# A change to a kernel

A Trainium2 kernel in raw Bass for eight cores. Each change is traced through the code before it is run; then its result is given, and at the end why.

## The inputs

The reference program's inputs, by name, type and shape, before any split over the cores:

~~~text
x: float32 [4, 256, 128]
ctx_768: float32 [4, 256, 96]
L0_xattn_ln1_g: float32 [128]
L0_xattn_ln1_b: float32 [128]
L0_xattn_ln2_g: float32 [128]
L0_xattn_ln2_b: float32 [128]
L0_xattn_ln3_g: float32 [128]
L0_xattn_ln3_b: float32 [128]
L0_xattn_sa_wq: float32 [128, 1024]
L0_xattn_sa_wk: float32 [128, 1024]
L0_xattn_sa_wv: float32 [128, 1024]
L0_xattn_sa_wo: float32 [1024, 128]
L0_xattn_sa_bo: float32 [128]
L0_xattn_ca_wq: float32 [128, 1024]
L0_xattn_ca_wk: float32 [96, 1024]
L0_xattn_ca_wv: float32 [96, 1024]
L0_xattn_ca_wo: float32 [1024, 128]
L0_xattn_ca_bo: float32 [128]
L0_xattn_ff_w1: float32 [128, 1024]
L0_xattn_ff_b1: float32 [1024]
L0_xattn_ff_w2: float32 [512, 128]
L0_xattn_ff_b2: float32 [128]
L1_xattn_ln1_g: float32 [128]
L1_xattn_ln1_b: float32 [128]
L1_xattn_ln2_g: float32 [128]
L1_xattn_ln2_b: float32 [128]
L1_xattn_ln3_g: float32 [128]
L1_xattn_ln3_b: float32 [128]
L1_xattn_sa_wq: float32 [128, 128]
L1_xattn_sa_bq: float32 [128]
L1_xattn_sa_wk: float32 [128, 128]
L1_xattn_sa_bk: float32 [128]
L1_xattn_sa_wv: float32 [128, 128]
L1_xattn_sa_bv: float32 [128]
L1_xattn_sa_wo: float32 [128, 128]
L1_xattn_sa_bo: float32 [128]
L1_xattn_ca_wq: float32 [128, 128]
L1_xattn_ca_bq: float32 [128]
L1_xattn_ca_wk: float32 [128, 96]
L1_xattn_ca_bk: float32 [128]
L1_xattn_ca_wv: float32 [128, 96]
L1_xattn_ca_bv: float32 [128]
L1_xattn_ca_wo: float32 [128, 128]
L1_xattn_ca_bo: float32 [128]
L1_xattn_mlp_w1: float32 [512, 128]
L1_xattn_mlp_b1: float32 [512]
L1_xattn_mlp_w2: float32 [128, 512]
L1_xattn_mlp_b2: float32 [128]
~~~

## The kernel

This version passes the check below. Parts that the changes do not touch are left out, as marked.

~~~python
from contextlib import ExitStack
import numpy as np
import concourse.bass as bass
from concourse import mybir
F32 = mybir.dt.float32
F32R = mybir.dt.float32r
ACT = mybir.ActivationFunctionType
ALU = mybir.AluOpType
AX = mybir.AxisListType
CORES = 8
P = 128
BATCHES, S, D, DC = 4, 256, 128, 96
OWN = S * BATCHES // CORES
HEADS = 16
HD0 = 64
SLOT = 32
DF = 512
TT = S // P
EPS = 1e-5
SCALE0, SCALE1 = 64 ** -0.5, 8 ** -0.5
UNITS = [(0, 0, 0), (0, 0, 1), (0, 1, 0), (0, 1, 1), (1, 0, 0), (1, 1, 0)]
BLOCKS = 8
LAST_GATE, LAST_UP = ("gate", 0, TT - 1), ("up", 0, TT - 1)
LN_G, LN_B = 0, 6
FF_B1 = 12
MLP_B1 = 20
MASK = 24
N_COLS = 26
ORDER = {
    "pe": """
        warm00 warm00 warm00 warm00 warm00 warm00 warm00 warm00 ln00 ctx10 warm00 ln01 v12 q00 k00 q01 S00 k01 S01 q02 v00 S02
        k02 S03 v01 T00 v02 q03 S04 k03 S05 k12 T01 T02 S06 v03 S07 T03 T04 k10 S10 PV00 T05 k11 S11 k13 PV01 S12 T06 S13 T07
        PV02 o00 S14 S15 T10 PV03 o01 S16 T11 T12 o02 o03 T13 PV10 v13 PV11 T14 ln10 v10 S17 q20 q21 T15 T16 o10 o11 PV12 S20
        T17 S21 o12 PV13 S22 S23 T20 o13 T21 v11 S24 S25 T22 PV20 ln11 S26 T23 S27 T24 q30 q31 PV21 T25 S30 S31 o20 PV22 S32 S33
        T26 T27 o21 o22 T30 S34 S35 T31 PV23 S36 T32 S37 T33 PV30 T34 T35 o23 PV31 T36 T37 PV32 o30 o31 PV33 ln20 o32 vbias00
        o33 gate00 up00 down00 ln21 warm00 gate01 up01 warm00 warm00 warm00 ln30 down01 k41 k40 q41 ln31 q40 k42 k43 S40 v41 v40
        S41 k50 S42 T40 S43 T41 k51 S44 v50 S45 T42 PV40 T43 S46 R40 vbias01 S47 T44 T45 R41 PV41 R42 T46 T47 PV42 R43 o40 PV43
        o41 o42 o43 warm00 warm00 warm00 warm00 ln40 q50 q51 S50 warm00 warm00 warm00 warm00 S51 S52 T50 S53 T51 R50 S54 T52
        PV50 S55 T53 R51 S56 T54 o50 PV51 S57 T55 o51 T56 R52 warm00 warm00 T57 PV52 warm00 R53 PV53 o52 o53 warm00 warm00
        warm00 warm00 warm00 ln50 up10 warm00 up11 warm00 down10
    """,
    "act": """
        wsplit00 ctx10 wsplit01 v12 wsplit02 q00 k00 q01 wsplit03 k01 S00 q02 S01 v00 k02 S02 v01 S03 v02 q03 k03 S04 k12 S05
        T01 v03 S06 T03 k10 S07 S10 T05 PV00 k11 k13 S11 PV01 S12 T07 S13 PV02 S14 PV03 T11 T13 PV10 v13 S15 S16 PV11 v10 S17
        q21 T15 q20 PV12 T17 S20 S21 PV13 S22 S23 v11 T21 S24 S25 PV20 S26 T23 q30 q31 S27 PV21 T25 S30 S31 PV22 S32 S33 T27 S34
        S35 PV23 T31 S36 T33 S37 PV30 T35 PV31 T37 PV32 PV33 gate00 gate01 k41 k40 q40 q41 k42 k43 v41 S40 S41 v40 k50 S42 S43
        k51 v50 S44 S45 R40 T43 S46 S47 R41 R42 T47 R43 q50 q51 S50 S51 S52 R50 S53 S54 T53 S55 R51 S56 S57 R52 T57 R53 up10
        up11
    """,
    "dve": """
        stat00 stat01 z00 wsplit00 z01 ln00 ctx10 ln01 wsplit01 q00 k00 q01 S00 k01 S01 N00 q02 N01 S02 k02 S03 N02 T00 N03 q03
        S04 k03 S05 N04 k12 T02 N05 S06 S07 scale10 N06 k10 S10 N07 N10 T04 scale11 S11 k11 k13 N11 S12 S13 N12 N13 T06 S14 S15
        N14 T10 T12 add00 S16 stat10 z10 N15 T14 ln10 N16 S17 N17 T16 q20 S20 S21 N20 N21 S22 q21 S23 N22 T20 add10 stat11 S24
        z11 N23 S25 T22 N24 S26 ln11 S27 T24 N25 N26 q30 q31 N27 S30 S31 S32 N30 N31 S33 T26 N32 T30 S34 N33 S35 N34 S36 N35 T32
        S37 N36 N37 T34 T36 add20 stat20 z20 ln20 vbias00 add30 stat21 z21 up00 ln21 down00 stat30 z30 up01 ln30 down01 stat31
        k41 z31 k40 ln31 q41 q40 k42 k43 S40 S41 R40 S42 T40 S43 k50 T41 R41 S44 S45 k51 T42 S46 R42 PV40 vbias01 S47 T44 T45
        R43 PV41 T46 PV42 PV43 add40 stat40 z40 ln40 q50 q51 S50 S51 S52 R50 T50 S53 T51 S54 R51 T52 S55 PV50 S56 T54 R52 PV51
        S57 T55 T56 R53 PV52 PV53 add50 stat50 z50 ln50 down10
    """,
# ... lines 60 to 65 left out
def orders():
    return {engine: [(word[:-2], int(word[-2]), int(word[-1])) for word in words.split()] for engine, words in ORDER.items()}
def splitter(j):
    return "dve" if j < 2 else "pool"
def copier(g):
    if g >= 4 * BLOCKS:
        return "act" if g % 4 == 3 else "dve"
    return "act" if g % 2 else "dve"
def normer(g):
    return "dve" if g >= 4 * BLOCKS - 2 else "pool"
def signals_of(task):
    kind, u, i = task
# ... lines 78 to 89 left out
        engine = normer(BLOCKS * u + i)
        return [("rd_ready", "dve", 1), ("normed_" + engine, engine, 1)]
    if kind in ("q", "k"):
        return [("side_ready", "pe", 1)] + ([("qk_hi", "act", 1), ("qk_lo", "dve", 1)] if u < 4 else [("qk1_low", "act", 1), ("qk1_ready", "dve", 1)])
    if kind == "S":
        return [("scores_ready", "pe", 1), ("max_done", "dve", 1), ("probs_ready", "act", 1)]
    if kind == "PV":
# ... lines 97 to 111 left out
def slots_of(task):
    kind, u, i = task
    half = i % 2
    return (2 * half, 2 * half + 1), S if (kind, u) == ("k", 5) else P
SIDE = ("ln", "ctx", "q", "k", "v", "vbias", "gate", "up", "down", "R")
def is_side(task):
    return task[0] in SIDE and task != LAST_GATE and not (task[0] == "q" and task[1] >= 4)
def release_of(task):
    kind, u, _ = task
    if kind in ("q", "k"):
        return "qk_lo" if u < 4 else "qk1_ready"
    if kind == "up":
        return "act0_ready" if u == 0 else "act1_ready"
    return {"ln": "h32_ready", "ctx": "c_hi_ready", "v": "v_ready", "vbias": "bias_ready", "gate": "gelu", "down": "x_ready", "R": "r_ready"}[kind]
class Counts:
    def __init__(self, order):
        self.at, self.total, self.bank, self.before = {}, {}, {}, {}
# ... lines 129 to 135 left out
        for n, task in enumerate(sides):
            self.bank[task] = n % 2
            self.before[task] = sides[n - 2] if n >= 2 else None
        for kind in ("PV", "o"):
# ... lines 140 to 142 left out
def block_task(kind, g):
    u, b = divmod(g, BLOCKS)
    return (kind, u, b // 2 if kind in ("PV", "R") else b)
def two_before(u, i):
    n = 4 * (u - 4) + i - 2
    return None if n < 0 else (4 + n // 4, n % 4)
def heads_of(u, b):
    return (4 * (b // 2) + b % 2, 4 * (b // 2) + 2 + b % 2) if u < 4 else (2 * b, 2 * b + 1)
def build(nc, x_in, ctx_in, wqk_sa, wq_ca, wk_ca, wv0_sa, wv0_ca, wo0, w1_0, w2_0,
          wqk1_sa, wq1_ca, wk1_ca, wv1_sa, wv1_ca, wo1, w1_1, w2_1, cols_in, qk_bias_in, rows_in, vcols_in, ident_in, out):
    order = orders()
    counts = Counts(order)
    with ExitStack() as ctx:
        def sb(name, shape, dt=F32):
            return ctx.enter_context(nc.sbuf_tensor(name, shape, dt))
# ... lines 158 to 164 left out
        wqk1_sas = sb("wqk1_sa_s", [P, 2, 512])
        wq1_cas, wk1_cas = sb("wq1_ca_s", [P, 512]), sb("wk1_ca_s", [DC, 512])
# ... lines 167 to 170 left out
        cols = sb("cols", [P, N_COLS])
        rows = sb("rows", [P, 6, D])
        vcols = sb("vcols", [P, 2, 4, P])
        ident = sb("ident", [P, P])
        half_neg = sb("half_neg", [P, TT])
        qk_bias = sb("qk_bias", [P, 2 * P + 2 * S])
        ones, unread = sb("ones", [P, P]), sb("unread", [P, 1])
        X = sb("x_res", [P, TT, D])
        stats, mv = sb("stats", [P, TT, 6]), sb("mv", [P, TT, 2])
# ... lines 180 to 184 left out
        C = sb("ctx_tokens", [P, TT, DC])
        c32 = sb("c32", [DC, S])
        c_hi, c_lo = sb("c_hi", [DC, S], F32R), sb("c_lo", [DC, S], F32R)
        q_hi, q_lo, k_hi, k_lo = ([sb(f"{x}_{part}{c}", [P, 8, S], F32R) for c in range(2)] for x in "qk" for part in ("hi", "lo"))
        V0 = [sb(f"v0_{c}", [P, TT, 1024]) for c in range(2)]
        q1 = q_lo[0][:, 4:6, :].rearrange("p a b -> p (a b)").rearrange("p (c q) -> p c q", c=4)
        k1 = [q_lo[0][:, 0:4, :], k_lo[0][:, 0:4, :]]
# ... lines 192 to 198 left out
        neg_max = sb("neg_max", [P, 4, 2])
        den, rd = sb("den", [P, 4, 2]), sb("rd", [P, 4, 2])
        rd_wide, r_rows = sb("rd_wide", [P, 2, 4, SLOT]), sb("r_rows", [P, 2, P])
        gate = sb("gate", [P, 4, P])
        hidden = sb("hidden", [P, 4, P])
        banks = [ctx.enter_context(nc.psum_tensor(f"bank{i}", [P, 512], F32)) for i in range(8)]
        score_bank = banks[0:2]
        t_bank = banks[2:4]
# ... lines 207 to 209 left out
        sem = lambda name: ctx.enter_context(nc.semaphore(name))
        side_ready, scores_ready, t_ready, pv_done, o_part = (
            sem("side_ready"), sem("scores_ready"), sem("t_ready"), sem("pv_done"), sem("o_part"))
# ... lines 213 to 217 left out
        q_scaled = sem("q_scaled")
        qk_hi, qk_lo, qk1_low, qk1_ready, v_ready = sem("qk_hi"), sem("qk_lo"), sem("qk1_low"), sem("qk1_ready"), sem("v_ready")
# ... lines 220 to 224 left out
        gelu, act0_ready, act1_ready = sem("gelu"), sem("act0_ready"), sem("act1_ready")
# ... lines 226 to 228 left out
            qk1_low, qk1_ready, v_ready, max_done, probs_ready, rd_ready, normed_pool, normed_dve, t_copied_act, t_copied_dve,
            o_copied, x_ready, bias_ready, gelu, act0_ready, act1_ready, q_scaled, rd_spread, r_ready, o_scaled)}
        assert set(counts.total) == set(sems)
        consts_set, ones_set, qk_bias_loaded = sem("consts_set"), sem("ones_set"), sem("qk_bias_loaded")
        x_loaded, consts_loaded, rows_loaded, ctx_loaded = sem("x_loaded"), sem("consts_loaded"), sem("rows_loaded"), sem("ctx_loaded")
        wqk_loaded = [sem(f"wqk_sa{j}_loaded") for j in range(4)]
        wk_ca_loaded, wk_ca_hi_loaded, wq_ca_loaded = sem("wk_ca_loaded"), sem("wk_ca_hi_loaded"), sem("wq_ca_loaded")
# ... lines 236 to 247 left out
        def full(t):
            return t[tuple(slice(None) for _ in t.shape)]
        def nth(signal, *task):
            return counts.at[signal.name, task]
        def x_update(n, tt):
            return ("down", 0, tt) if n == 3 else ("add", UNITS.index({1: (0, 0, tt), 2: (0, 1, tt), 4: (1, 0, 0), 5: (1, 1, 0)}[n]), 0)
        def h_of(n, tt):
            return (h_ff if n % 3 == 2 else h32)[:, tt * P:(tt + 1) * P]
        def t_copied(g):
            return sems["t_copied_" + copier(g)]
        def out_of_pv(u):
            return o_copied if u < 4 else o_scaled
        def bank_of(task):
            return side_bank[counts.bank[task]] if is_side(task) else t_bank[task[2]]
        def lows_of(task):
            w = len(slots_of(task)[0]) * slots_of(task)[1]
            return qk1_lows[:, counts.bank[task], 0:w] if is_side(task) else o_un[:, 4 + 2 * task[2]:6 + 2 * task[2], :].rearrange("p a b -> p (a b)")
        def w_lo_ready(j):
            return sems["w_lo_" + splitter(j)]
        def len_of(task):
            return 4 if task[1] >= 2 else 2
        def part_of(task, low):
            kind, u, i = task
            n = len_of(task)
            cross = int(u in (1, 2, 3))
            dst = ((q_hi, q_lo) if kind == "q" else (k_hi, k_lo))[low][cross]
            tokens = slice(0, S) if u < 2 else slice(UNITS[u][2] * P, (UNITS[u][2] + 1) * P)
            return dst[:, n * i:n * (i + 1), tokens]
        with nc.Block() as block:
            @block.sync
            def _(sp):
                sp.dma_start(X[:, :, :], x_in.rearrange("(t p) d -> p t d", p=P)).then_inc(x_loaded, 16)
                sp.dma_start(full(ident), ident_in).then_inc(consts_loaded, 16)
                sp.dma_start(C[:, :, :], ctx_in.rearrange("(t p) d -> p t d", p=P)).then_inc(ctx_loaded, 16)
                sp.dma_start(full(wv0[1]), wv0_ca).then_inc(w_loaded["wv0c"], 16)
                for j in range(1, 4):
                    sp.dma_start(wqk_f[:, j, :, :], wqk_sa[:, j, :, :]).then_inc(wqk_loaded[j], 16)
                sp.dma_start(full(wv0[0]), wv0_sa).then_inc(w_loaded["wv0"], 16)
                sp.dma_start(full(rows), rows_in).then_inc(rows_loaded, 16)
                sp.dma_start(wk_ca_f, wk_ca).then_inc(wk_ca_loaded, 16)
                sp.dma_start(full(wq_ca_s), wq_ca).then_inc(wq_ca_loaded, 16)
                for n in range(4):
                    sp.dma_start(qk_bias[SLOT * n:SLOT * n + 2, :], qk_bias_in[n, :, :]).then_inc(qk_bias_loaded, 16)
                for k in ("wo0", "kv1c", "vb", "ff0", "qkv1", "ff1"):
                    for dst, src in weights[k]:
                        sp.dma_start(full(dst), src).then_inc(w_loaded[k], 16)
                sp.wait_ge(x_ready, nth(x_ready, "down", 1, 0))
                sp.dma_start(out, X[:, 0, :]).then_inc(stored, 16)
                sp.wait_ge(stored, 16)
            @block.gpsimd
            def _(pool):
                nc.gpsimd.memset(half_neg[:, :], -0.5).then_inc(consts_set, 1)
                nc.gpsimd.memset(V1[0][:, :, :, :], 0.0).then_inc(consts_set, 1)
                pool.wait_ge(consts_set, 2)
                for task in order["pool"]:
                    kind, u, i = task
                    if kind == "stat":
                        pool.wait_ge(var_eps, nth(var_eps, *task))
                        nc.gpsimd.tensor_tensor(rstd[:, i:i + 1], ve[:, i:i + 1], half_neg[:, 0:1], ALU.pow).then_inc(rstd_ready, 1)
                        if (u, i) == (0, TT - 1):
                            pool.dma_start(full(wk_ca_hi), wk_ca).then_inc(wk_ca_hi_loaded, 16)
                    elif kind == "z":
                        pool.wait_ge(z_ready, nth(z_ready, *task))
                        if u == 0:
                            pool.wait_ge(rows_loaded, 16)
                        if u in (3, 4):
                            pool.wait_ge(bias_ready, nth(bias_ready, "vbias", 0, u - 3))
                        nc.gpsimd.tensor_tensor(X[:, i, :], X[:, i, :], rows[:, u, :], ALU.add).then_inc(x_bias, 1)
                    elif kind == "wsplit" and u == 0:
                        pool.wait_ge(w_hi_ready, nth(w_hi_ready, *task))
                        nc.gpsimd.tensor_tensor(wqk_lo[:, i, :, :], wqk_f[:, i, :, :], wqk_hi[:, i, :, :].bitcast(F32), ALU.subtract).then_inc(w_lo_pool, 1)
                    elif kind == "wsplit" and u == 1:
                        pool.wait_ge(wk_ca_loaded, 16)
                        pool.wait_ge(wk_ca_hi_loaded, 16)
                        cs = slice(i * 512, (i + 1) * 512)
                        nc.gpsimd.tensor_tensor(wk_ca_lo[:, cs], wk_ca_f[:, cs], wk_ca_hi[:, cs].bitcast(F32), ALU.subtract).then_inc(ca_lo_ready, 1)
                        if i == 1:
                            pool.wait_ge(ca_lo_ready, nth(ca_lo_ready, *task))
                            nc.gpsimd.memset(V1[1][:, :, :, :], 0.0).then_inc(consts_set, 1)
                    elif kind == "N":
                        g = BLOCKS * u + i
                        pool.wait_ge(rd_ready, nth(rd_ready, *task))
                        nc.gpsimd.tensor_tensor(probs[:, g % 4, :, :], probs[:, g % 4, :, :], rd[:, g % 4, :].unsqueeze(2).to_broadcast([P, 2, S]),
                                                ALU.mult).then_inc(normed_pool, 1)
                    elif kind == "R":
                        slot = (BLOCKS * u + 2 * i) % 4
                        pool.wait_ge(rd_ready, nth(rd_ready, *task))
                        if two_before(u, i):
                            pool.wait_ge(side_ready, nth(side_ready, "R", *two_before(u, i)))
                        nc.gpsimd.tensor_copy(rd_wide[:, i % 2, :, :], rd[:, slot:slot + 2, :].rearrange("p a b -> p (a b)").unsqueeze(2)
                                              .to_broadcast([P, 4, SLOT])).then_inc(rd_spread, 1)
            @block.tensor
            def _(pe):
                mm = nc.tensor.matmul
                def side(task):
                    before = counts.before[task]
                    if before is not None:
                        freed = sems[release_of(before)]
                        pe.wait_ge(freed, nth(freed, *before))
                    return side_bank[counts.bank[task]]
                def split_product(o, w_h, w_l, a_h, a_l):
                    mm(o, w_h, a_h, start=True, stop=False)
                    mm(o, w_h, a_l, start=False, stop=False)
                    return mm(o, w_l, a_h, start=False, stop=True)
                blocks_scored = 0
                for task in order["pe"]:
# ... lines 354 to 398 left out
                    elif kind in ("q", "k"):
                        b = side(task) if is_side(task) else bank_of(task)
                        n, tt, which = 3 + UNITS[u][1], i // 2, "qk".index(kind)
                        cs, w = slots_of(task)
                        row = SLOT * (2 * UNITS[u][1] + which)
                        if kind == "q":
                            pe.wait_ge(q_scaled, nth(q_scaled, "scale", 1, u - 4))
                            if (u, i) == (4, LAST_GATE[2]):
                                pe.wait_ge(gelu, nth(gelu, *LAST_GATE))
                            g = BLOCKS * u - 2 + i
                            pe.wait_ge(t_copied(g), nth(t_copied(g), *block_task("T", g)))
                        pe.wait_ge(qk_bias_loaded, 64)
                        half = cs[0] // 2
                        mm(b[:, 0:2 * w], qk_bias[row:row + 2, half * P:(half + 1) * P], qk_bias[row:row + 2, 2 * P + S - w:2 * P + S + w],
                           start=True, stop=False, tile_position=(row, 0))
                        if (kind, u) == ("k", 5):
                            pe.wait_ge(w_loaded["kv1c"], 16 * len(weights["kv1c"]))
                            pe.wait_ge(c32_ready, nth(c32_ready, "ctx", 1, 0))
                            weight, tokens = wk1_cas, c32[:, :]
                        else:
                            pe.wait_ge(w_loaded["qkv1"], 16 * len(weights["qkv1"]))
                            pe.wait_ge(h32_ready, nth(h32_ready, "ln", n, tt))
                            weight, tokens = wq1_cas if u == 5 else wqk1_sas[:, which, :], h_of(n, tt)
                        for j, c in enumerate(cs):
                            last = mm(b[:, j * w:(j + 1) * w], weight[:, c * P:(c + 1) * P], tokens, start=False, stop=(j == 1))
                        last.then_inc(side_ready, 1)
                    elif kind == "v" and u < 2:
                        b = side(task)
# ... lines 427 to 558 left out
                    elif kind == "down":
                        b = side(task)
                        w = (w2_0s, w2_1s)[u]
                        act_ready = (act0_ready, act1_ready)[u]
                        for k in range(4):
                            pe.wait_ge(act_ready, nth(act_ready, "up", 0, i) - 3 + k if u == 0 else nth(act_ready, "up", 1, k // 2) - 1 + k % 2)
                            last = mm(b[:, 0:D], hidden[:, k, :], w[:, k, :], start=(k == 0), stop=(k == 3))
                        last.then_inc(side_ready, 1)
            @block.scalar
            def _(act):
                act.dma_start(wqk_f[:, 0, :, :], wqk_sa[:, 0, :, :]).then_inc(wqk_loaded[0], 16)
                act.dma_start(full(cols), cols_in).then_inc(consts_loaded, 16)
                fn = nc.scalar.activation
                for task in order["act"]:
# ... lines 573 to 578 left out
                    elif kind == "ctx":
                        act.wait_ge(side_ready, nth(side_ready, *task))
                        fn(c32[:, :], b[0:DC, 0:S], ACT.Copy).then_inc(c32_ready, 1)
                        fn(c_hi[:, :], b[0:DC, 0:S], ACT.Copy).then_inc(c_hi_ready, 1)
                    elif kind in ("q", "k") and u < 4:
                        act.wait_ge(side_ready, nth(side_ready, *task))
                        fn(part_of(task, 0), b[:, :].rearrange("p (a c) -> p a c", a=len_of(task)), ACT.Copy, scale=SCALE0 if kind == "q" else 1.0)\
                            .then_inc(qk_hi, 1)
                    elif kind in ("q", "k"):
                        act.wait_ge(side_ready, nth(side_ready, *task))
                        which = "qk".index(kind)
                        if (kind, u) == ("q", 4):
                            act.wait_ge(o_part, nth(o_part, "o", 3, 3))
                        lows = lows_of(task)
                        fn(lows.bitcast(F32R), b[:, 0:lows.shape[1]], ACT.Copy, scale=cols[:, MASK + which:MASK + which + 1]).then_inc(qk1_low, 1)
                    elif kind == "v":
                        act.wait_ge(side_ready, nth(side_ready, *task))
                        if u < 2:
                            tt, half = i % 2, i // 2
                            fn(V0[u][:, tt, half * 512:(half + 1) * 512], b[:, :], ACT.Copy).then_inc(v_ready, 1)
                        else:
                            act.wait_ge(consts_set, 3)
                            tts = slice(i, i + 1) if u == 4 else slice(0, TT)
                            n = tts.stop - tts.start
                            fn(V1[u - 4][:, tts, :, 0:8], b[:, 0:n * P].rearrange("p (t h d) -> p t h d", t=n, d=8), ACT.Copy).then_inc(v_ready, 1)
                    elif kind == "S":
                        g = BLOCKS * u + i
# ... lines 606 to 622 left out
                    elif kind == "PV":
                        act.wait_ge(pv_done, nth(pv_done, *task))
                        if u >= 1:
                            act.wait_ge(o_part, nth(o_part, "o", u - 1, i))
                        fn(o_un[:, 2 * i:2 * i + 2, :].rearrange("p a b -> p (a b)"), pv_bank[:, 0:2 * P], ACT.Copy).then_inc(o_copied, 1)
                    elif kind == "R":
                        act.wait_ge(side_ready, nth(side_ready, *task))
                        if two_before(u, i):
                            act.wait_ge(o_scaled, nth(o_scaled, "PV", *two_before(u, i)))
                        fn(r_rows[:, i % 2, :], b[:, 0:P], ACT.Copy).then_inc(r_ready, 1)
                    elif kind == "gate":
                        act.wait_ge(side_ready, nth(side_ready, *task))
                        if i == 1:
                            act.wait_ge(act0_ready, nth(act0_ready, "up", 0, 0))
                        for c in range(4):
                            k = FF_B1 + 4 + c
                            fn(gate[:, c, :], b[:, c * P:(c + 1) * P], ACT.Gelu, bias=cols[:, k:k + 1]).then_inc(gelu, 1)
                        if i == 1:
                            act.wait_ge(ones_set, 1)
                            fn(unread[:, :], ones[:, 0:1], ACT.Exp)
                    elif kind == "up":
                        act.wait_ge(side_ready, nth(side_ready, *task))
                        for j in range(2):
                            c = 2 * i + j
                            fn(hidden[:, c, :], b[:, j * P:(j + 1) * P], ACT.Gelu, bias=cols[:, MLP_B1 + c:MLP_B1 + c + 1]).then_inc(act1_ready, 1)
            @block.vector
            def _(dve):
                tt_op = nc.vector.tensor_tensor
                nc.vector.memset(ones[:, :], 1.0).then_inc(ones_set, 1)
                for task in order["dve"]:
                    kind, u, i = task
# ... lines 654 to 671 left out
                    elif kind == "ln":
# ... lines 673 to 678 left out
                        if u == 0:
# ... lines 680 to 682 left out
                            dve.wait_ge(h_hi_ready, nth(h_hi_ready, *task))
                            tt_op(lo, h, hi.bitcast(F32), ALU.subtract).then_inc(h_lo_ready, 1)
                    elif kind == "ctx":
                        dve.wait_ge(c_hi_ready, nth(c_hi_ready, *task))
                        tt_op(c_lo[:, :], c32[:, :], c_hi[:, :].bitcast(F32), ALU.subtract).then_inc(c_lo_ready, 1)
                    elif kind in ("q", "k") and u < 4:
                        dve.wait_ge(qk_hi, nth(qk_hi, *task))
                        nc.vector.scalar_tensor_tensor(part_of(task, 1), b[:, :].rearrange("p (a c) -> p a c", a=len_of(task)),
                                                       SCALE0 if kind == "q" else 1.0, part_of(task, 0).bitcast(F32), ALU.mult, ALU.subtract)\
                            .then_inc(qk_lo, 1)
                    elif kind in ("q", "k"):
                        dve.wait_ge(qk1_low, nth(qk1_low, *task))
                        cs, w = slots_of(task)
                        first = i // 2 * P if u == 4 else 0
                        dst = q1[:, cs[0]:cs[1] + 1, :] if kind == "q" else k1[u - 4][:, cs[0]:cs[1] + 1, first:first + w]
                        per_tile = lambda x: x.rearrange("p (c q) -> p c q", c=len(cs))
                        tt_op(dst, per_tile(b[:, 0:len(cs) * w]), per_tile(lows_of(task)), ALU.subtract).then_inc(qk1_ready, 1)
                    elif kind == "S":
                        g = BLOCKS * u + i
                        dve.wait_ge(scores_ready, nth(scores_ready, *task))
                        scores = score_bank[g % 2][:, :].rearrange("p (a b) -> p a b", a=2)
                        nc.vector.tensor_reduce(neg_max[:, g % 4, :], scores, AX.X, ALU.max, negate=True).then_inc(max_done, 1)
                    elif kind == "N":
                        g = BLOCKS * u + i
                        dve.wait_ge(probs_ready, nth(probs_ready, "S", u, i))
                        nc.vector.reciprocal(rd[:, g % 4, :], den[:, g % 4, :]).then_inc(rd_ready, 1)
                        if normer(g) == "dve":
                            dve.wait_ge(rd_ready, nth(rd_ready, *task))
# ... lines 711 to 738 left out
                    elif kind == "down":
                        dve.wait_ge(x_bias, nth(x_bias, "z", 3 * u + 2, i))
                        dve.wait_ge(side_ready, nth(side_ready, *task))
                        tt_op(X[:, i, :], b[:, 0:D], X[:, i, :], ALU.add).then_inc(x_ready, 1)
                    elif kind == "vbias":
                        dve.wait_ge(side_ready, nth(side_ready, *task))
                        dve.wait_ge(rows_loaded, 16)
                        tt_op(rows[:, 3 + i, :], b[:, 0:D], rows[:, 3 + i, :], ALU.add).then_inc(bias_ready, 1)
                    elif kind == "scale":
                        dve.wait_ge(w_loaded["qkv1"], 16 * len(weights["qkv1"]))
                        dve.wait_ge(qk_bias_loaded, 64)
                        row = 2 * SLOT * i
                        for x in ((wqk1_sas[:, 0, :], wq1_cas[:, :])[i], qk_bias[row:row + 2, 0:2 * P]):
                            nc.vector.tensor_scalar(x, x, SCALE1, None, ALU.mult).then_inc(q_scaled, 1)
                    elif kind == "up":
                        for c in range(4):
                            dve.wait_ge(side_ready, nth(side_ready, *task) - (task == LAST_UP and c < 2))
                            dve.wait_ge(gelu, nth(gelu, "gate", 0, i) - 3 + c)
                            k = FF_B1 + c
                            o = pv_bank[:, (c - 2) * P:(c - 1) * P] if task == LAST_UP and c >= 2 else b[:, c * P:(c + 1) * P]
                            nc.vector.scalar_tensor_tensor(hidden[:, c, :], o, cols[:, k:k + 1], gate[:, c, :],
                                                           ALU.add, ALU.mult).then_inc(act0_ready, 1)
def arrange(i):
    f = lambda name: np.asarray(i[name])
    a = {}
    q, k = (f(f"L0_xattn_sa_w{c}").reshape(D, 4, 256) for c in "qk")
    a["wqk_sa"] = np.stack([q, k], 2)
    a["wq_ca"], a["wk_ca"] = f("L0_xattn_ca_wq"), f("L0_xattn_ca_wk")
    a["wv0_sa"], a["wv0_ca"] = f("L0_xattn_sa_wv"), f("L0_xattn_ca_wv")
    a["wo0"] = np.stack([f(f"L0_xattn_{k}_wo").reshape(8, P, D) for k in ("sa", "ca")]).transpose(2, 0, 1, 3)
    a["w1_0"] = f("L0_xattn_ff_w1")
    a["w2_0"] = f("L0_xattn_ff_w2").reshape(4, P, D).transpose(1, 0, 2)
    order = [4 * r + c for c in range(4) for r in range(4)]
    in_slots = (np.arange(4) < 3)[None, :, None, None]
    slots = lambda w: np.where(in_slots, w.reshape(HEADS, 1, 8, -1)[order], np.zeros(1, w.dtype)).reshape(512, -1)
    pad = lambda w: np.concatenate([w.reshape(HEADS, 8, -1), np.zeros((HEADS, SLOT - 8, w.shape[-1] if w.ndim > 1 else 1), w.dtype)], 1).reshape(512, -1)
    q, k = [f(f"L1_xattn_sa_w{c}") for c in "qk"]
    a["wqk1_sa"] = np.stack([slots(q).T, slots(k).T], 1)
    a["wq1_ca"], a["wk1_ca"] = slots(f("L1_xattn_ca_wq")).T, slots(f("L1_xattn_ca_wk")).T
    a["wv1_sa"], a["wv1_ca"] = f("L1_xattn_sa_wv").T, f("L1_xattn_ca_wv").T
    a["wo1"] = np.stack([pad(f(f"L1_xattn_{c}_wo").T).reshape(4, P, D) for c in ("sa", "ca")]).transpose(2, 0, 1, 3)
    a["w1_1"] = f("L1_xattn_mlp_w1").T
    a["w2_1"] = f("L1_xattn_mlp_w2").T.reshape(4, P, D).transpose(1, 0, 2)
    cols = np.zeros((P, N_COLS), np.float32)
    for layer in range(2):
        for n in range(3):
            cols[:, LN_G + layer * 3 + n] = f(f"L{layer}_xattn_ln{n + 1}_g")
            cols[:, LN_B + layer * 3 + n] = f(f"L{layer}_xattn_ln{n + 1}_b")
    cols[:, FF_B1:FF_B1 + 8] = f("L0_xattn_ff_b1").reshape(8, P).T
    cols[:, MLP_B1:MLP_B1 + 4] = f("L1_xattn_mlp_b1").reshape(4, P).T
    for wi, copy in enumerate((2, 1)):
        cols[np.repeat(np.arange(16) % 4 == copy, 8), MASK + wi] = 1
    a["cols"] = cols
    biases = np.stack([slots(f(f"L1_xattn_{c}_b{w}")).reshape(2, 2, P).transpose(1, 0, 2).reshape(2, 2 * P) for c in ("sa", "ca") for w in "qk"])
    a["qk_bias"] = np.concatenate([biases, np.broadcast_to(np.repeat(np.eye(2, dtype=biases.dtype), S, axis=1), (4, 2, 2 * S))], 2)
    row_names = [f"L0_xattn_{n}" for n in ("sa_bo", "ca_bo", "ff_b2")] + [f"L1_xattn_{n}" for n in ("sa_bo", "ca_bo", "mlp_b2")]
    a["rows"] = np.broadcast_to(np.stack([f(n) for n in row_names]), (P, 6, D))
    vb = np.stack([pad(f(f"L1_xattn_{c}_bv"))[:, 0].reshape(4, P) for c in ("sa", "ca")])
    a["vcols"] = np.broadcast_to(vb.transpose(2, 0, 1)[:, :, :, None], (P, 2, 4, P))
    a["ident"] = np.eye(P, dtype=np.float32)
    return a
def kernel(**inputs):
# ... lines 801 to 806 left out
    for core in range(CORES):
        s, half = divmod(core, halves)
# ... lines 809 to 811 left out
    args = [nc.dram_tensor(k, v.shape, mybir.dt.from_np(v.dtype), kind="ExternalInput").ap() for k, v in maps[0].items()]
    out = nc.dram_tensor("out", (OWN, D), F32, kind="ExternalOutput").ap()
# ... lines 814 to 817 left out
~~~

## The check

Each version is built for the chip and then run in the instruction-level simulator with its race detector on. The run must end, and the outputs must be finite and agree with the reference within bounds. A version can fail by a data race, a semaphore race, a deadlock, NaN or inf, wrong values, a read of memory that it has not written, or a refusal by the build. The simulator fills memory that was never written with NaN and refuses most reads of bytes that still belong to an earlier tile.

## Change 1, to the kernel above

~~~diff
--- before.py
+++ after.py
@@ -25,7 +25,8 @@
 FF_B1 = 12
 MLP_B1 = 20
 MASK = 24
-N_COLS = 26
+QK_BIAS = 26
+N_COLS = 58
 ORDER = {
     "pe": """
         warm00 warm00 warm00 warm00 warm00 warm00 warm00 warm00 ln00 ctx10 warm00 ln01 v12 q00 k00 q01 S00 k01 S01 q02 v00 S02
@@ -33,8 +34,8 @@
         PV02 o00 S14 S15 T10 PV03 o01 S16 T11 T12 o02 o03 T13 PV10 v13 PV11 T14 ln10 v10 S17 q20 q21 T15 T16 o10 o11 PV12 S20
         T17 S21 o12 PV13 S22 S23 T20 o13 T21 v11 S24 S25 T22 PV20 ln11 S26 T23 S27 T24 q30 q31 PV21 T25 S30 S31 o20 PV22 S32 S33
         T26 T27 o21 o22 T30 S34 S35 T31 PV23 S36 T32 S37 T33 PV30 T34 T35 o23 PV31 T36 T37 PV32 o30 o31 PV33 ln20 o32 vbias00
-        o33 gate00 up00 down00 ln21 warm00 gate01 up01 warm00 warm00 warm00 ln30 down01 k41 k40 q41 ln31 q40 k42 k43 S40 v41 v40
-        S41 k50 S42 T40 S43 T41 k51 S44 v50 S45 T42 PV40 T43 S46 R40 vbias01 S47 T44 T45 R41 PV41 R42 T46 T47 PV42 R43 o40 PV43
+        o33 gate00 up00 ln21 gate01 up01 down00 k50 down01 k51 ln30 v50 k41 k40 vbias01 ln31 q41 q40 k42 k43 S40 v41 v40
+        S41 S42 T40 S43 T41 S44 S45 T42 PV40 T43 S46 R40 S47 T44 T45 R41 PV41 R42 T46 T47 PV42 R43 o40 PV43
         o41 o42 o43 warm00 warm00 warm00 warm00 ln40 q50 q51 S50 warm00 warm00 warm00 warm00 S51 S52 T50 S53 T51 R50 S54 T52
         PV50 S55 T53 R51 S56 T54 o50 PV51 S57 T55 o51 T56 R52 warm00 warm00 T57 PV52 warm00 R53 PV53 o52 o53 warm00 warm00
         warm00 warm00 warm00 ln50 up10 warm00 up11 warm00 down10
@@ -43,8 +44,8 @@
         wsplit00 ctx10 wsplit01 v12 wsplit02 q00 k00 q01 wsplit03 k01 S00 q02 S01 v00 k02 S02 v01 S03 v02 q03 k03 S04 k12 S05
         T01 v03 S06 T03 k10 S07 S10 T05 PV00 k11 k13 S11 PV01 S12 T07 S13 PV02 S14 PV03 T11 T13 PV10 v13 S15 S16 PV11 v10 S17
         q21 T15 q20 PV12 T17 S20 S21 PV13 S22 S23 v11 T21 S24 S25 PV20 S26 T23 q30 q31 S27 PV21 T25 S30 S31 PV22 S32 S33 T27 S34
-        S35 PV23 T31 S36 T33 S37 PV30 T35 PV31 T37 PV32 PV33 gate00 gate01 k41 k40 q40 q41 k42 k43 v41 S40 S41 v40 k50 S42 S43
-        k51 v50 S44 S45 R40 T43 S46 S47 R41 R42 T47 R43 q50 q51 S50 S51 S52 R50 S53 S54 T53 S55 R51 S56 S57 R52 T57 R53 up10
+        S35 PV23 T31 S36 T33 S37 PV30 T35 PV31 T37 PV32 PV33 gate00 gate01 k50 k51 v50 k41 k40 q41 q40 k42 k43 v41 S40 S41 v40 S42 S43
+        S44 S45 R40 T43 S46 S47 R41 R42 T47 R43 q50 q51 S50 S51 S52 R50 S53 S54 T53 S55 R51 S56 S57 R52 T57 R53 up10
         up11
     """,
     "dve": """
@@ -52,8 +53,8 @@
         S04 k03 S05 N04 k12 T02 N05 S06 S07 scale10 N06 k10 S10 N07 N10 T04 scale11 S11 k11 k13 N11 S12 S13 N12 N13 T06 S14 S15
         N14 T10 T12 add00 S16 stat10 z10 N15 T14 ln10 N16 S17 N17 T16 q20 S20 S21 N20 N21 S22 q21 S23 N22 T20 add10 stat11 S24
         z11 N23 S25 T22 N24 S26 ln11 S27 T24 N25 N26 q30 q31 N27 S30 S31 S32 N30 N31 S33 T26 N32 T30 S34 N33 S35 N34 S36 N35 T32
-        S37 N36 N37 T34 T36 add20 stat20 z20 ln20 vbias00 add30 stat21 z21 up00 ln21 down00 stat30 z30 up01 ln30 down01 stat31
-        k41 z31 k40 ln31 q41 q40 k42 k43 S40 S41 R40 S42 T40 S43 k50 T41 R41 S44 S45 k51 T42 S46 R42 PV40 vbias01 S47 T44 T45
+        S37 N36 N37 T34 T36 add20 stat20 z20 ln20 vbias00 add30 stat21 z21 ln21 up00 up01 down00 stat30 z30 k50 down01 stat31 ln30 z31 k51
+        k41 k40 vbias01 ln31 q41 q40 k42 k43 S40 S41 R40 S42 T40 S43 T41 R41 S44 S45 T42 S46 R42 PV40 S47 T44 T45
         R43 PV41 T46 PV42 PV43 add40 stat40 z40 ln40 q50 q51 S50 S51 S52 R50 T50 S53 T51 S54 R51 T52 S55 PV50 S56 T54 R52 PV51
         S57 T55 T56 R53 PV52 PV53 add50 stat50 z50 ln50 down10
     """,
@@ -90,7 +91,7 @@
         engine = normer(BLOCKS * u + i)
         return [("rd_ready", "dve", 1), ("normed_" + engine, engine, 1)]
     if kind in ("q", "k"):
-        return [("side_ready", "pe", 1)] + ([("qk_hi", "act", 1), ("qk_lo", "dve", 1)] if u < 4 else [("qk1_low", "act", 1), ("qk1_ready", "dve", 1)])
+        return [("side_ready", "pe", 1)] + ([("qk_hi", "act", 1), ("qk_lo", "dve", 1)] if u < 4 else [("qk1_low", "act", 2), ("qk1_ready", "dve", 1)])
     if kind == "S":
         return [("scores_ready", "pe", 1), ("max_done", "dve", 1), ("probs_ready", "act", 1)]
     if kind == "PV":
@@ -149,7 +150,7 @@
 def heads_of(u, b):
     return (4 * (b // 2) + b % 2, 4 * (b // 2) + 2 + b % 2) if u < 4 else (2 * b, 2 * b + 1)
 def build(nc, x_in, ctx_in, wqk_sa, wq_ca, wk_ca, wv0_sa, wv0_ca, wo0, w1_0, w2_0,
-          wqk1_sa, wq1_ca, wk1_ca, wv1_sa, wv1_ca, wo1, w1_1, w2_1, cols_in, qk_bias_in, rows_in, vcols_in, ident_in, out):
+          wqk1_sa, wq1_ca, wk1_ca, wv1_sa, wv1_ca, wo1, w1_1, w2_1, cols_in, rows_in, vcols_in, ident_in, out):
     order = orders()
     counts = Counts(order)
     with ExitStack() as ctx:
@@ -173,7 +174,6 @@
         vcols = sb("vcols", [P, 2, 4, P])
         ident = sb("ident", [P, P])
         half_neg = sb("half_neg", [P, TT])
-        qk_bias = sb("qk_bias", [P, 2 * P + 2 * S])
         ones, unread = sb("ones", [P, P]), sb("unread", [P, 1])
         X = sb("x_res", [P, TT, D])
         stats, mv = sb("stats", [P, TT, 6]), sb("mv", [P, TT, 2])
@@ -229,7 +229,7 @@
             qk1_low, qk1_ready, v_ready, max_done, probs_ready, rd_ready, normed_pool, normed_dve, t_copied_act, t_copied_dve,
             o_copied, x_ready, bias_ready, gelu, act0_ready, act1_ready, q_scaled, rd_spread, r_ready, o_scaled)}
         assert set(counts.total) == set(sems)
-        consts_set, ones_set, qk_bias_loaded = sem("consts_set"), sem("ones_set"), sem("qk_bias_loaded")
+        consts_set, ones_set = sem("consts_set"), sem("ones_set")
         x_loaded, consts_loaded, rows_loaded, ctx_loaded = sem("x_loaded"), sem("consts_loaded"), sem("rows_loaded"), sem("ctx_loaded")
         wqk_loaded = [sem(f"wqk_sa{j}_loaded") for j in range(4)]
         wk_ca_loaded, wk_ca_hi_loaded, wq_ca_loaded = sem("wk_ca_loaded"), sem("wk_ca_hi_loaded"), sem("wq_ca_loaded")
@@ -262,6 +262,10 @@
         def lows_of(task):
             w = len(slots_of(task)[0]) * slots_of(task)[1]
             return qk1_lows[:, counts.bank[task], 0:w] if is_side(task) else o_un[:, 4 + 2 * task[2]:6 + 2 * task[2], :].rearrange("p a b -> p (a b)")
+        def bias_of(task, c, masked):
+            kind, u, _ = task
+            k = QK_BIAS + 16 * UNITS[u][1] + 8 * "qk".index(kind) + 4 * masked + c
+            return cols[:, k:k + 1]
         def w_lo_ready(j):
             return sems["w_lo_" + splitter(j)]
         def len_of(task):
@@ -286,8 +290,6 @@
                 sp.dma_start(full(rows), rows_in).then_inc(rows_loaded, 16)
                 sp.dma_start(wk_ca_f, wk_ca).then_inc(wk_ca_loaded, 16)
                 sp.dma_start(full(wq_ca_s), wq_ca).then_inc(wq_ca_loaded, 16)
-                for n in range(4):
-                    sp.dma_start(qk_bias[SLOT * n:SLOT * n + 2, :], qk_bias_in[n, :, :]).then_inc(qk_bias_loaded, 16)
                 for k in ("wo0", "kv1c", "vb", "ff0", "qkv1", "ff1"):
                     for dst, src in weights[k]:
                         sp.dma_start(full(dst), src).then_inc(w_loaded[k], 16)
@@ -400,17 +402,12 @@
                         b = side(task) if is_side(task) else bank_of(task)
                         n, tt, which = 3 + UNITS[u][1], i // 2, "qk".index(kind)
                         cs, w = slots_of(task)
-                        row = SLOT * (2 * UNITS[u][1] + which)
                         if kind == "q":
                             pe.wait_ge(q_scaled, nth(q_scaled, "scale", 1, u - 4))
                             if (u, i) == (4, LAST_GATE[2]):
                                 pe.wait_ge(gelu, nth(gelu, *LAST_GATE))
                             g = BLOCKS * u - 2 + i
                             pe.wait_ge(t_copied(g), nth(t_copied(g), *block_task("T", g)))
-                        pe.wait_ge(qk_bias_loaded, 64)
-                        half = cs[0] // 2
-                        mm(b[:, 0:2 * w], qk_bias[row:row + 2, half * P:(half + 1) * P], qk_bias[row:row + 2, 2 * P + S - w:2 * P + S + w],
-                           start=True, stop=False, tile_position=(row, 0))
                         if (kind, u) == ("k", 5):
                             pe.wait_ge(w_loaded["kv1c"], 16 * len(weights["kv1c"]))
                             pe.wait_ge(c32_ready, nth(c32_ready, "ctx", 1, 0))
@@ -420,7 +417,7 @@
                             pe.wait_ge(h32_ready, nth(h32_ready, "ln", n, tt))
                             weight, tokens = wq1_cas if u == 5 else wqk1_sas[:, which, :], h_of(n, tt)
                         for j, c in enumerate(cs):
-                            last = mm(b[:, j * w:(j + 1) * w], weight[:, c * P:(c + 1) * P], tokens, start=False, stop=(j == 1))
+                            last = mm(b[:, j * w:(j + 1) * w], weight[:, c * P:(c + 1) * P], tokens, start=True, stop=True)
                         last.then_inc(side_ready, 1)
                     elif kind == "v" and u < 2:
                         b = side(task)
@@ -589,8 +586,13 @@
                         which = "qk".index(kind)
                         if (kind, u) == ("q", 4):
                             act.wait_ge(o_part, nth(o_part, "o", 3, 3))
-                        lows = lows_of(task)
-                        fn(lows.bitcast(F32R), b[:, 0:lows.shape[1]], ACT.Copy, scale=cols[:, MASK + which:MASK + which + 1]).then_inc(qk1_low, 1)
+                        act.wait_ge(consts_loaded, 32)
+                        if kind == "q":
+                            act.wait_ge(q_scaled, nth(q_scaled, "scale", 1, u - 4))
+                        lows, (cs, w) = lows_of(task).bitcast(F32R), slots_of(task)
+                        for j, c in enumerate(cs):
+                            fn(lows[:, j * w:(j + 1) * w], b[:, j * w:(j + 1) * w], ACT.Identity, scale=cols[:, MASK + which:MASK + which + 1],
+                               bias=bias_of(task, c, 1)).then_inc(qk1_low, 1)
                     elif kind == "v":
                         act.wait_ge(side_ready, nth(side_ready, *task))
                         if u < 2:
@@ -691,12 +693,14 @@
                                                        SCALE0 if kind == "q" else 1.0, part_of(task, 0).bitcast(F32), ALU.mult, ALU.subtract)\
                             .then_inc(qk_lo, 1)
                     elif kind in ("q", "k"):
-                        dve.wait_ge(qk1_low, nth(qk1_low, *task))
                         cs, w = slots_of(task)
                         first = i // 2 * P if u == 4 else 0
-                        dst = q1[:, cs[0]:cs[1] + 1, :] if kind == "q" else k1[u - 4][:, cs[0]:cs[1] + 1, first:first + w]
-                        per_tile = lambda x: x.rearrange("p (c q) -> p c q", c=len(cs))
-                        tt_op(dst, per_tile(b[:, 0:len(cs) * w]), per_tile(lows_of(task)), ALU.subtract).then_inc(qk1_ready, 1)
+                        for j, c in enumerate(cs):
+                            dst = q1[:, c, :] if kind == "q" else k1[u - 4][:, c, first:first + w]
+                            dve.wait_ge(qk1_low, nth(qk1_low, *task) - 1 + j)
+                            last = nc.vector.scalar_tensor_tensor(dst, b[:, j * w:(j + 1) * w], bias_of(task, c, 0),
+                                                                  lows_of(task)[:, j * w:(j + 1) * w], ALU.add, ALU.subtract)
+                        last.then_inc(qk1_ready, 1)
                     elif kind == "S":
                         g = BLOCKS * u + i
                         dve.wait_ge(scores_ready, nth(scores_ready, *task))
@@ -746,9 +750,9 @@
                         tt_op(rows[:, 3 + i, :], b[:, 0:D], rows[:, 3 + i, :], ALU.add).then_inc(bias_ready, 1)
                     elif kind == "scale":
                         dve.wait_ge(w_loaded["qkv1"], 16 * len(weights["qkv1"]))
-                        dve.wait_ge(qk_bias_loaded, 64)
-                        row = 2 * SLOT * i
-                        for x in ((wqk1_sas[:, 0, :], wq1_cas[:, :])[i], qk_bias[row:row + 2, 0:2 * P]):
+                        dve.wait_ge(consts_loaded, 32)
+                        k = QK_BIAS + 16 * i
+                        for x in ((wqk1_sas[:, 0, :], wq1_cas[:, :])[i], cols[:, k:k + 8]):
                             nc.vector.tensor_scalar(x, x, SCALE1, None, ALU.mult).then_inc(q_scaled, 1)
                     elif kind == "up":
                         for c in range(4):
@@ -788,9 +792,12 @@
     cols[:, MLP_B1:MLP_B1 + 4] = f("L1_xattn_mlp_b1").reshape(4, P).T
     for wi, copy in enumerate((2, 1)):
         cols[np.repeat(np.arange(16) % 4 == copy, 8), MASK + wi] = 1
+    for n, (c, w) in enumerate((c, w) for c in ("sa", "ca") for w in "qk"):
+        bias = slots(f(f"L1_xattn_{c}_b{w}")).reshape(4, P).T
+        k = QK_BIAS + 8 * n
+        cols[:, k:k + 4] = bias
+        cols[:, k + 4:k + 8] = np.where(cols[:, MASK + n % 2:MASK + n % 2 + 1] == 1, bias, np.zeros_like(bias))
     a["cols"] = cols
-    biases = np.stack([slots(f(f"L1_xattn_{c}_b{w}")).reshape(2, 2, P).transpose(1, 0, 2).reshape(2, 2 * P) for c in ("sa", "ca") for w in "qk"])
-    a["qk_bias"] = np.concatenate([biases, np.broadcast_to(np.repeat(np.eye(2, dtype=biases.dtype), S, axis=1), (4, 2, 2 * S))], 2)
     row_names = [f"L0_xattn_{n}" for n in ("sa_bo", "ca_bo", "ff_b2")] + [f"L1_xattn_{n}" for n in ("sa_bo", "ca_bo", "mlp_b2")]
     a["rows"] = np.broadcast_to(np.stack([f(n) for n in row_names]), (P, 6, D))
     vb = np.stack([pad(f(f"L1_xattn_{c}_bv"))[:, 0].reshape(4, P) for c in ("sa", "ca")])
~~~

### Trace

1. The diff, in order.
- Constants: `QK_BIAS = 26`, `N_COLS` 26 to 58; `cols` grows by 128 bytes per partition.
- `ORDER["pe"]`: `down00` moves behind `up01`; k50, k51, v50, vbias01 move earlier; six warm tasks leave this stretch.
- `ORDER["act"]`: k50, k51, v50 follow gate01; q41 precedes q40.
- `ORDER["dve"]`: `up00 ln21 down00 stat30 z30 up01` becomes `ln21 up00 up01 down00 stat30 z30 k50 down01`.
- `signals_of`: `qk1_low` counts 2 per task.
- Buffer `qk_bias`, its DMAs and its semaphore go.
- `bias_of` is new and indexes `cols`.
- PE q/k: the bias matmul goes; each half gets `start=True, stop=True`.
- ACT q/k: two `Identity` activations replace one Copy.
- DVE q/k: two `scalar_tensor_tensor` replace one subtract.
- DVE scale: `cols[:, k:k + 8]` replaces the `qk_bias` slice.
- `arrange`: fills columns 26 to 57.

2. Column indices. For q of unit 4 `bias_of` gives 26 + c and 30 + c masked. K of unit 4 gives 34 + c and 38 + c. Q of unit 5 starts at 42 and k at 50, ending at 57. `arrange` writes `k:k + 4` and `k + 4:k + 8` for n = 0..3, matching. Scale i = 0 covers 26..33 and i = 1 covers 42..49, the q columns only. The mask uses n % 2, as `which` does. This closes.

3. Who writes `cols` before these reads? The ACT DMA raises `consts_loaded` together with the ident DMA, and 32 is both in full. ACT waits for 32, and for q also for `q_scaled` at the scale task's last count. DVE k reads come behind `qk1_low`, raised after ACT's wait. This closes.

4. Matmul flags. Is a partial sum lost when the second `start=True` clears the bank's written bits? The Trainium skill's PSUM page says that only bits are cleared and data stays. Each half is one complete matmul, so nothing accumulates afterwards. For k50, w = 256 and the halves fill 0:256 and 256:512, exactly one bank. This closes.

5. Operands. DVE takes one PSUM tensor, one SBUF tensor and a [P, 1] SBUF scalar, all starting at partition 0. ACT takes scale and bias as [P, 1] columns. Both forms are legal.

6. Does the new order deadlock? Side tasks now run vbias00, gate00, up00, ln21, up01, down00, k50, down01, k51, ln30, v50, k41, k40, vbias01, ln31, k42, k43. Each waits for the release two before it.
- ln21 waits for gate00's gelu on ACT; DVE's ln21 before up00 therefore progresses.
- up01 waits for up00's `act0_ready`; down00 waits for ln21; k50 waits for up01.
- k51 waits for DVE k50, which stands before DVE ln30. v50 waits for DVE k51, which needs no v50.
- vbias01 waits for DVE k41; ln31 waits for DVE k40. ACT's k50 k51 v50 k41 k40 matches PE.
No cycle appears in the printed dependencies. The pool order is left out; the relative order of DVE's stat and z tasks is unchanged.

7. Are the low buffers reused too early? k50 and k51 have equal bank parity and share a slice of `qk1_lows`. PE starts k51 only after `qk1_ready` of k50, and ACT waits for k51's `side_ready`. This closes.

8. What protects `hidden` when down00 moves? It is one buffer, `sb("hidden", [P, 4, P])`, and both token tiles use `hidden[:, c, :]`. In the old DVE order down00 stood before up01, and DVE's down00 waits `side_ready` for PE's down00. That was the write-after-read guard: up01 could not overwrite `hidden` until the down00 matmuls had finished.

9. The new order by hand. Let `act0_ready` end up00 at 4.
- DVE up00 writes hidden[0..3], raising the count to 4.
- PE issues gate01, then up01, then down00. down00 waits for ln21's release and for `nth(act_ready, "up", 0, 0) - 3 + k`, that is 1, 2, 3, 4. All are already met.
- DVE up01 c = 0 waits for `side_ready` at up01's first signal and the first gelu of gate01, then writes hidden[0]. At c = 3 it waits for up01's last signal and the fourth gelu, then writes hidden[3].
- PE reads hidden[0] in down00 k = 0 and hidden[3] in k = 3. These come after up01 on PE, so no `side_ready` value for which DVE waits covers them.

10. Does another wait order the two? ACT's gate01 waits for `act0_ready` of up00, which says that tile 0 was written, not read. DVE's own down00 is now behind up01. PE's down00 thresholds are lower bounds satisfied by up00, so they do not hold PE until up01 either. The printed PE down and DVE up branches are complete. Hence reads of tile 0's `hidden` and writes of tile 1's are unordered on every schedule. If DVE gets ahead, down00 also uses tile 1's values.

11. Does the split in ACT and DVE keep bank accesses apart? DVE j = 0 waits for `nth(qk1_low, *task) - 1 + 0`, which the first ACT activation meets. It then reads `b[:, 0:w]` while ACT's second activation may read `b[:, w:2 * w]` of the same bank and quadrants. The PSUM page of the Trainium skill states that two engines in one bank and quadrant collide even when both read disjoint columns. The old single Copy finished before DVE read. This is a second unordered conflict, though a detector may treat two reads more leniently.

12. Weighing. No deadlock or build refusal shows in the printed lines. The `hidden` conflict comes first in program order and is unordered whatever the timing; the PSUM overlap in k50 follows. Wrong values would be a consequence of the first, but the race detector should report the race itself. The forecast is a data race on `hidden` between DVE up01 and PE down00.

Verdict before the run: it fails with a data race (chance of passing: 4 in 100).

### Result

The version failed with a data race.

~~~text
RaceCondition: Single-core race (core 0)
WRITE(hidden) without proper synchronization with prior op READ(hidden) which is PE instruction #614, but this WRITE is only synchronized with PE instructions through #611.
Prior Instruction I-1217 :  PE Matmult wait:S[act0_ready]>=1 out=[dt.float32@bank7_set:[[512, 128], [1, 128]]] in=[dt.float32@w2_0s_set:[[512, 128], [1, 128]], dt.float32@hidden_set:[[512, 128], [1, 128]]] start_tensor_calc=True stop_tensor_calc=False tile_size=(128, 128) tile_position=(0, 0) 
Current Instruction I-2512 : DVE TensorScalarPtr wait:S[gelu]>=5 out=[dt.float32@hidden_set:[[512, 128], [1, 128]]] in=[dt.float32@bank6_set:[[512, 128], [1, 128]], dt.float32@cols_set+12:[[58, 128], [1, 1]], dt.float32@gate_set:[[512, 128], [1, 128]]] op0=AluOpType.add reverse0=False op1=AluOpType.mult reverse1=False apply_transpose=False is_tensor_scalar_addr=False is_scalar_tensor_tensor=True is_tensor_tensor_scan=False negate_second_output=False  update:S[act0_ready]++1
Prior Instruction Traceback:
  File
~~~

## Trying a fix

Steps 8 to 10 found this: I-2512, DVE's up01 write of hidden[0], waits for gelu 5; PE reads #614 (I-1217, down00) but is covered only through #611. The write needs down00's side_ready. Step 11's early PSUM read is mended too. The traceback is cut.

~~~diff
--- before.py
+++ after.py
@@ -696,7 +696,7 @@
                         cs, w = slots_of(task)
                         first = i // 2 * P if u == 4 else 0
+                        dve.wait_ge(qk1_low, nth(qk1_low, *task))
                         for j, c in enumerate(cs):
                             dst = q1[:, c, :] if kind == "q" else k1[u - 4][:, c, first:first + w]
-                            dve.wait_ge(qk1_low, nth(qk1_low, *task) - 1 + j)
                             last = nc.vector.scalar_tensor_tensor(dst, b[:, j * w:(j + 1) * w], bias_of(task, c, 0),
                                                                   lows_of(task)[:, j * w:(j + 1) * w], ALU.add, ALU.subtract)
@@ -756,4 +756,6 @@
                             nc.vector.tensor_scalar(x, x, SCALE1, None, ALU.mult).then_inc(q_scaled, 1)
                     elif kind == "up":
+                        if task == LAST_UP:
+                            dve.wait_ge(side_ready, nth(side_ready, "down", 0, 0))
                         for c in range(4):
                             dve.wait_ge(side_ready, nth(side_ready, *task) - (task == LAST_UP and c < 2))
~~~

The last matmul of down00 signals side_ready, so every up01 write follows its reads. PE's down00 needs only ln21 and up00, both earlier on DVE, and k50 comes later, so no cycle forms. The full qk1_low count separates ACT's and DVE's bank reads. The remaining risk is a second fault from the early k50, k51 or v50 in buffers whose declarations are left out; that is less likely than a pass. Chance of passing: 80 in 100.

The patched version passed the check.

The run confirms that both hunks together pass; the patched version was not run on a chip, and no run tested the `qk1_low` hunk alone. The `hidden` wait cures the fault, though it gives up an overlap: c < 2 no longer starts at `up01`'s first signal. "The write needs down00's side_ready" is too narrow: `down00` between `ln21` and `up01` on PE would order the write as well, since `up01`'s own `side_ready` would then cover the reads (not run). The risk that the try named for the early `k50`, `k51` and `v50` rests on left-out lines; this run showed no fault there.

## Why change 1 failed

The deciding rule comes from the code's waits, and the message confirms it: a write must be ordered behind earlier reads of those bytes. Before the change at least two waits did that. DVE's `down00` stood before `up01`, and PE's `up01` stood behind `down00`, so `up01`'s own `side_ready` covered the reads too. A chip could be harmed as well: the engines run independently, so `down00` could multiply tile 1's values (not run).

The trace in hindsight. The forecast was right, with the real cause. Steps 8 to 10 decided it; step 9's c = 0 write and k = 0 read are the reported pair.

False, step 1: "six warm tasks leave this stretch"; the diff removes four, one after `ln21` and three after `up01`. Incomplete, step 8: DVE's `down00` wait was not the only guard, since `up01`'s own `side_ready` wait did the same in the old PE order.

Step 6 left the pool order open, as it is not printed. Step 11's ACT and DVE overlap in one bank holds by the PSUM page, but neither result settles it: the first run stopped at another fault, and the patched version lacks the overlap, because `dve.wait_ge(qk1_low, nth(qk1_low, *task))` waits for both activations.

To carry over. When engine orders are rearranged around a single shared buffer, check which wait kept the next tile's write behind the last tile's reads, and whether some wait before the write still covers those reads. `up01`'s own `side_ready` wait stayed in place here, but its count no longer covered them.
